# A change to a kernel

A Trainium2 kernel in raw Bass. Each change is traced through the code before it is run; then its result is given, and at the end why.

## The reference

~~~python
import numpy as np
import jax
import jax.numpy as jnp
def _softmax(x, axis=-1):
    return jax.nn.softmax(x, axis=axis)
def _gelu(x):
    return jax.nn.gelu(x, approximate=True)
def _silu(x):
    return jax.nn.silu(x)
def _sigmoid(x):
    return jax.nn.sigmoid(x)
def _layernorm(x, axis=-1, eps=1e-05):
    m = jnp.mean(x, axis=axis, keepdims=True)
    v = jnp.var(x, axis=axis, keepdims=True)
    return (x - m) / jnp.sqrt(v + eps)
def _scatter_add(tgt, idx, src, axis=0):
    return tgt.at[idx].add(src)
def _segment_sum(src, seg, n):
    return jax.ops.segment_sum(src, seg, n)
kernel_name = 'mk_rec_standalone_d1_rec_r8_6679c5'
def setup_inputs(seed: int=0):
    np.random.seed(seed)
    _w = jnp.asarray
    def _rec_inputs():
        import jax
        import jax.numpy as jnp
        _rk = jax.random.key(seed)
        r_x = 0.00021031 + 1.00007 * jax.random.normal(jax.random.fold_in(_rk, 1), (2048, 64, 128), jnp.float32)
        return r_x
    r_x = _rec_inputs()
    def _L0_rec_setup():
        import jax, jax.numpy as jnp
        import numpy as np
        NUM_FEATURES = 64
        _IU, _JU = np.triu_indices(NUM_FEATURES, k=1)
        key = jax.random.key(seed)
        x = jax.random.normal(key, (512, NUM_FEATURES, 128), dtype=jnp.float32)
        return {'x': x}
    _L0_rec_all = _L0_rec_setup()
    _L0_rec_in = {k: v for k, v in _L0_rec_all.items() if k in ()}
    del _L0_rec_all
    return {'r_x': r_x}
def reference(r_x):
    import jax
    import jax.numpy as jnp
    def _L0_rec_ref(x):
        import jax, jax.numpy as jnp
        import numpy as np
        NUM_FEATURES = 64
        _IU, _JU = np.triu_indices(NUM_FEATURES, k=1)
        gram = jnp.einsum('bfd,bgd->bfg', x, x)
        return gram[:, _IU, _JU]
    y = _L0_rec_ref(r_x)
    return y
_drawn_inputs = setup_inputs
def setup_inputs(seed=0):
    import zlib
    import numpy as np
    out = dict(_drawn_inputs(seed))
    spreads = {}
    factors = {}
    for name, (base, spread) in spreads.items():
        noise = np.random.default_rng([zlib.crc32(name.encode()), seed]).standard_normal(out[name].shape)
        drawn = base * np.exp(spread * noise) if base else spread * noise
        out[name] = jnp.asarray(drawn.astype(out[name].dtype))
    for name, factor in factors.items():
        out[name] = (out[name] * factor).astype(out[name].dtype)
    return out
~~~

## The kernel

This version passes the check below.

~~~python
def build(nc, x, out):
    import concourse.bass as bass
    import concourse.mybir as mybir
    from contextlib import ExitStack
    fp32 = mybir.dt.float32
    ALU = mybir.AluOpType
    P = 128
    BLK = 32
    B, F, D = x.shape
    NOUT = out.shape[1]
    HF = F // 2
    FPP = 8
    UB = P * FPP // F
    HP = P // 2
    UNITS = B // UB
    PAIRS = UB // 2
    GU = BLK // PAIRS
    GROUPS = UNITS // GU
    SG = 2
    SU = SG * GU
    STORES = GROUPS // SG
    XS, TS, XTS, GS, QS = 8, 4, 4, 4, 2
    BODY = QS * SU
    TURNS = UNITS // BODY
    BG = BODY // GU
    PBODY = 2 * GU
    STEP = TS // 2
    PTURNS = UNITS // PBODY
    assert BODY % XS == BODY % XTS == PBODY % XS == PBODY % XTS == PBODY % GS == 2 * PBODY % TS == 0
    assert PBODY % STEP == 0
    assert UNITS == TURNS * BODY == PTURNS * PBODY
    N0 = sum(F - 1 - i for i in range(HF))
    N1 = NOUT - N0
    SQ = HF * F + HF
    UPPER = [(0, i, 2) for i in range(0, HF - 2, 2)] + [(0, HF - 2, 1), (0, HF - 1, 1)]
    LOWER = [(1, i, 2) for i in range(0, HF - 2, 2)] + [(1, HF - 2, 1)]
    BOTH = [piece for pair in zip(UPPER, LOWER) for piece in pair] + [UPPER[-1]]
    NP = len(BOTH)
    STORE_AT = SU - 2
    x_units = x.rearrange("(u b) (g t) d -> u (b g) (t d)", b=UB, t=FPP)
    out_stores = out.rearrange("(s g b h) n -> s h b g n", g=SG, b=BLK, h=2)
    with ExitStack() as ctx:
        def sb(name, shape):
            return ctx.enter_context(nc.sbuf_tensor(name, shape, fp32))
        def sem(name):
            return ctx.enter_context(nc.semaphore(name))
        x_sb = sb("x_sb", [P, XS, FPP * D])
        xt_sb = sb("xt_sb", [P, XTS, UB * F])
        gram_sb = sb("gram_sb", [P, 2, F, BLK])
        square = sb("square", [P, QS, SG, SQ])
        upper = sb("upper", [P, QS, SG, N0])
        lower = sb("lower", [P, QS, SG, N1])
        ident = sb("ident", [P, P])
        xt_ps = ctx.enter_context(nc.psum_tensor("xt_ps", [P, TS, FPP, HP], fp32))
        gram_ps = ctx.enter_context(nc.psum_tensor("gram_ps", [P, GS, F, PAIRS], fp32))
        ident_zeroed = sem("ident_zeroed")
        ident_ready = sem("ident_ready")
        padded = sem("padded")
        loaded = [sem(f"loaded{s}") for s in range(XS)]
        begun = sem("begun")
        transposed = sem("transposed")
        moved = sem("moved")
        grams = sem("grams")
        evicted = sem("evicted")
        swapped = sem("swapped")
        packed = sem("packed")
        packed_up = sem("packed_up")
        packed_low = sem("packed_low")
        stored = [sem(f"stored{s}") for s in range(QS)]
        block = ctx.enter_context(nc.Block())
        def known(turn):
            return isinstance(turn, int)
        def turns(eng, body):
            body(0)
            with eng.Fori(1, TURNS) as turn:
                body(turn)
        def store_half(eng, turn, s, g0, g1, half):
            p0, rows, cols = ((0, upper, slice(0, N0)), (HF, lower, slice(N0, NOUT)))[half]
            for h in range(2):
                q0 = h * F + p0
                eng.dma_start(out_stores[turn * QS + s, h, :, g0:g1, cols],
                              rows[q0:q0 + BLK, s, g0:g1, :]).then_inc(stored[s], 16)
        def pack(eng, copy, done, before, s, g0, g1, pieces, apart):
            for n, (half, i, count) in enumerate(pieces):
                rows, j0 = ((upper, 0), (lower, HF))[half]
                if before is not None:
                    eng.wait_ge(done, before + n - apart + 1)
                elif n >= apart:
                    eng.wait_ge(done, n - apart + 1)
                width = F - 1 - j0 - i
                at = sum(F - 1 - j0 - r for r in range(i))
                start = (s * SG + g0) * SQ + (j0 + i + 1) * HF + i
                src = bass.AP(square[:, :, :, :].tensor, start,
                              [[QS * SG * SQ, P], [SQ, g1 - g0], [HF + 1, count], [HF, width]])
                dst = rows[:, s, g0:g1, at:at + count * width].rearrange("p a (r j) -> p a r j", r=count)
                copy(dst, src).then_inc(done, 1)
        @block.gpsimd
        def _(pool):
            nc.gpsimd.memset(ident[:, :], 0.0).then_inc(ident_zeroed, 1)
            pool.wait_ge(ident_zeroed, 1)
            nc.gpsimd.affine_select(out=ident[:, :], in_=ident[:, :], compare_op=ALU.not_equal, fill=1.0,
                                    base=0, pattern=[[-1, P]], channel_multiplier=1).then_inc(ident_ready, 1)
            pool.wait_ge(padded, 1)
            for n in range(STORES - 1):
                turn, s = n // QS, n % QS
                pool.wait_ge(swapped, (n + 1) * SG)
                if turn > 0:
                    pool.wait_ge(stored[s], turn * 64)
                pack(pool, nc.gpsimd.tensor_copy, packed, n * NP if n else None, s, 0, SG, BOTH, 2)
            pool.wait_ge(swapped, GROUPS - 1)
            pool.wait_ge(stored[QS - 1], (TURNS - 1) * 64)
            pack(pool, nc.gpsimd.tensor_copy, packed, (STORES - 1) * NP, QS - 1, 0, SG - 1, BOTH, 2)
        @block.sync
        def _(sp):
            def body(turn):
                for k in range(BODY):
                    if not (known(turn) and k < XS):
                        sp.wait_ge(transposed, 2 * (turn * BODY + k - XS + 1))
                    sp.dma_start(x_sb[:, k % XS, :], x_units[turn * BODY + k]).then_inc(loaded[k % XS], 16)
            turns(sp, body)
            t, s = TURNS - 1, QS - 1
            sp.wait_ge(packed, (STORES - 1) * NP)
            for half in range(2):
                store_half(sp, t, s - 1, 0, SG, half)
            sp.wait_ge(packed, STORES * NP)
            for half in range(2):
                store_half(sp, t, s, 0, SG - 1, half)
            sp.wait_ge(packed_low, len(LOWER))
            store_half(sp, t, s, SG - 1, SG, 1)
            sp.wait_ge(packed_up, len(UPPER))
            store_half(sp, t, s, SG - 1, SG, 0)
            for s in range(QS):
                sp.wait_ge(stored[s], 64 * (TURNS + (s == QS - 1)))
        @block.tensor
        def _(pe):
            def transpose_unit(turn, k):
                pe.wait_ge(loaded[k % XS], 16 * (turn * (PBODY // XS) + k // XS + 1))
                if not (known(turn) and turn * 2 * PBODY + 2 * k < TS):
                    pe.wait_ge(moved, turn * 2 * PBODY + 2 * k + 2 - TS)
                pe.sem_inc(begun, 1)
                for t in range(FPP):
                    for half in range(2):
                        p0 = half * HP
                        last = nc.tensor.transpose(xt_ps[:, (2 * k + half) % TS, t, :],
                                                   x_sb[p0:p0 + HP, k % XS, t * D:(t + 1) * D],
                                                   ident[p0:p0 + HP, p0:p0 + HP])
                        if t == FPP - 1:
                            last.then_inc(transposed, 1)
            def gram_unit(turn, k):
                pe.wait_ge(moved, 2 * (turn * PBODY + k + 1))
                if not (known(turn) and turn * PBODY + k < GS):
                    pe.wait_ge(evicted, turn * PBODY + k - GS + 1)
                for m in range(PAIRS):
                    for h in range(2):
                        xb = xt_sb[:, k % XTS, (2 * m + h) * F:(2 * m + h + 1) * F]
                        last = nc.tensor.matmul(gram_ps[h * F:(h + 1) * F, k % GS, :, m], xb, xb,
                                                start=True, stop=True)
                last.then_inc(grams, 1)
            def body(turn):
                for k0 in range(0, PBODY, STEP):
                    for k in range(k0, k0 + STEP):
                        transpose_unit(turn, k)
                    if not (known(turn) and turn * PBODY + k0 < STEP):
                        for k in range(k0 - STEP, k0):
                            gram_unit(turn, k)
            pe.wait_ge(ident_ready, 1)
            body(0)
            with pe.Fori(1, PTURNS) as turn:
                body(turn)
            for k in range(PBODY - STEP, PBODY):
                gram_unit(PTURNS - 1, k)
        @block.scalar
        def _(act):
            def move_half(turn, k, half):
                act.wait_ge(transposed, 2 * (turn * BODY + k) + half + 1)
                if half == 0 and not (known(turn) and turn * BODY + k < XTS):
                    act.wait_ge(grams, turn * BODY + k - XTS + 1)
                dst = xt_sb[:, k % XTS, half * HP * FPP:(half + 1) * HP * FPP].rearrange("d (c t) -> d c t", t=FPP)
                nc.scalar.copy(dst, xt_ps[:, (2 * k + half) % TS, :, :].rearrange("d t c -> d c t")).then_inc(moved, 1)
            def store(turn, s):
                act.wait_ge(packed, (turn * QS + s + 1) * NP)
                for half in range(2):
                    store_half(act, turn, s, 0, SG, half)
            def body(turn):
                for k in range(BODY):
                    for half in range(2):
                        move_half(turn, k, half)
                    if k % SU == STORE_AT and not (known(turn) and turn == 0):
                        store(turn - 1, k // SU)
            turns(act, body)
            act.wait_ge(padded, 1)
            act.wait_ge(swapped, GROUPS)
            act.wait_ge(stored[QS - 1], (TURNS - 1) * 64)
            pack(act, nc.scalar.copy, packed_low, None, QS - 1, SG - 1, SG, LOWER, 1)
        @block.vector
        def _(dve):
            nc.vector.memset(square[:, :, :, HF * F:SQ], 0.0).then_inc(padded, 1)
            def evict_unit(turn, k):
                dve.wait_ge(grams, turn * BODY + k + 1)
                g = k // GU
                if k % GU == 0 and not (known(turn) and turn * BG + g < 2):
                    dve.wait_ge(swapped, turn * BG + g - 1)
                m = k % GU * PAIRS
                nc.vector.tensor_copy(gram_sb[:, g % 2, :, m:m + PAIRS], gram_ps[:, k % GS, :, :]).then_inc(evicted, 1)
            def swap_group(turn, g):
                for u in range(GU):
                    evict_unit(turn, g * GU + u)
                dve.wait_ge(evicted, (turn * BG + g + 1) * GU)
                s, a = g // SG, g % SG
                if a == 0 and not (known(turn) and turn == 0):
                    dve.wait_ge(packed, (turn * QS + s - QS + 1) * NP)
                nc.vector.transpose(square[:, s, a, 0:HF * F].rearrange("p (j i) -> p j i", j=F),
                                    gram_sb[:, g % 2, :, :]).then_inc(swapped, 1)
            def body(turn):
                for g in range(BG):
                    swap_group(turn, g)
            body(0)
            with dve.Fori(1, TURNS) as turn:
                body(turn)
            dve.wait_ge(padded, 1)
            dve.wait_ge(swapped, GROUPS)
            dve.wait_ge(stored[QS - 1], (TURNS - 1) * 64)
            pack(dve, nc.vector.tensor_copy, packed_up, None, QS - 1, SG - 1, SG, UPPER, 1)
_IN = "r_x"
def kernel(**inputs):
    import numpy as np
    import concourse.bacc as bacc
    from concourse import mybir
    from concourse.bass_utils import run_bass_kernel_spmd
    a = np.ascontiguousarray(inputs[_IN])
    batches, features, _ = a.shape
    nc = bacc.Bacc("TRN2", target_bir_lowering=False, num_devices=1)
    x = nc.dram_tensor("x", a.shape, mybir.dt.float32, kind="ExternalInput").ap()
    out = nc.dram_tensor("out", (batches, features * (features - 1) // 2), mybir.dt.float32,
                         kind="ExternalOutput").ap()
    build(nc, x, out)
    r = run_bass_kernel_spmd(nc, [{"x": a}], core_ids=[0])
    return r.results[0]["out"]
~~~

## The check

Each version is built for the chip and then run in the instruction-level simulator with its race detector on. The run must end, and the outputs must be finite and agree with the reference within bounds. A version can fail by a data race, a semaphore race, a deadlock, NaN or inf, wrong values, a read of memory that it has not written, or a refusal by the build. The simulator fills memory that was never written with NaN and refuses most reads of bytes that still belong to an earlier tile. The race detector takes semaphore waits and drains, with what follows from them, as order. Queue order serves between TensorE's matmuls and transposes, except in the row-tile case below; on another engine it does not order a compute instruction's write after an earlier compute instruction's read, whatever the distance. It also counts as data races, when nothing orders them, two engines on one PSUM bank and 32-partition quadrant, reads included; two matmuls from different row tiles of one tiling mode into one bank and quadrant; and two Pool instructions in which different Q7 cores both read or both write the same 16 partitions, the cores being counted from each operand's start partition. A wait on an engine's compute instruction covers its earlier compute instructions. Most reads of SBUF or PSUM bytes last written under another tensor's name are refused, padding included.

## Change 1, to the kernel above

~~~diff
--- before.py
+++ after.py
@@ -19,11 +19,11 @@
     SG = 2
     SU = SG * GU
     STORES = GROUPS // SG
-    XS, TS, XTS, GS, QS = 8, 4, 4, 4, 2
+    XS, TS, XTS, GS, QS = 16, 4, 4, 4, 2
     BODY = QS * SU
     TURNS = UNITS // BODY
     BG = BODY // GU
-    PBODY = 2 * GU
+    PBODY = 4 * GU
     STEP = TS // 2
     PTURNS = UNITS // PBODY
     assert BODY % XS == BODY % XTS == PBODY % XS == PBODY % XTS == PBODY % GS == 2 * PBODY % TS == 0
@@ -112,16 +112,24 @@
             pack(pool, nc.gpsimd.tensor_copy, packed, (STORES - 1) * NP, QS - 1, 0, SG - 1, BOTH, 2)
         @block.sync
         def _(sp):
+            def store(turn, s):
+                sp.wait_ge(packed, (turn * QS + s + 1) * NP)
+                for half in range(2):
+                    store_half(sp, turn, s, 0, SG, half)
             def body(turn):
                 for k in range(BODY):
-                    if not (known(turn) and k < XS):
+                    if not (known(turn) and turn * BODY + k < XS):
                         sp.wait_ge(transposed, 2 * (turn * BODY + k - XS + 1))
                     sp.dma_start(x_sb[:, k % XS, :], x_units[turn * BODY + k]).then_inc(loaded[k % XS], 16)
-            turns(sp, body)
+                    if k % SU == STORE_AT and not (known(turn) and turn < 2):
+                        store(turn - 2, k // SU)
+            body(0)
+            body(1)
+            with sp.Fori(2, TURNS) as turn:
+                body(turn)
             t, s = TURNS - 1, QS - 1
-            sp.wait_ge(packed, (STORES - 1) * NP)
-            for half in range(2):
-                store_half(sp, t, s - 1, 0, SG, half)
+            for n in range(STORES - 4, STORES - 1):
+                store(n // QS, n % QS)
             sp.wait_ge(packed, STORES * NP)
             for half in range(2):
                 store_half(sp, t, s, 0, SG - 1, half)
@@ -177,16 +185,10 @@
                     act.wait_ge(grams, turn * BODY + k - XTS + 1)
                 dst = xt_sb[:, k % XTS, half * HP * FPP:(half + 1) * HP * FPP].rearrange("d (c t) -> d c t", t=FPP)
                 nc.scalar.copy(dst, xt_ps[:, (2 * k + half) % TS, :, :].rearrange("d t c -> d c t")).then_inc(moved, 1)
-            def store(turn, s):
-                act.wait_ge(packed, (turn * QS + s + 1) * NP)
-                for half in range(2):
-                    store_half(act, turn, s, 0, SG, half)
             def body(turn):
                 for k in range(BODY):
                     for half in range(2):
                         move_half(turn, k, half)
-                    if k % SU == STORE_AT and not (known(turn) and turn == 0):
-                        store(turn - 1, k // SU)
             turns(act, body)
             act.wait_ge(padded, 1)
             act.wait_ge(swapped, GROUPS)
~~~

### Trace

1. The hunks, in order.
- Constants: `XS` goes 8 to 16 (`x_sb`, `loaded`, their slot indices), and `PBODY` goes `2 * GU` to `4 * GU` (TensorE loop body, `PTURNS`).
- Sync: gains `store(turn, s)`, the load guard becomes `turn * BODY + k < XS`, the loop peels `body(0)` and `body(1)` then runs `Fori(2, TURNS)`, and stores are issued for `turn - 2`. The tail stores `range(STORES - 4, STORES - 1)`.
- Scalar: `store` and its call are removed, with the waits on `packed` inside it.

2. Constants by hand: UB = 16, UNITS = 128, PAIRS = 8, GU = 4, GROUPS = 32, SU = 8, STORES = 16, BODY = 16, TURNS = 8, BG = 4, STORE_AT = 6. New PBODY = 16 and PTURNS = 8. The asserts hold: 16 % 16, 16 % 4 and 32 % 4 are 0, 16 % 2 is 0, and 128 = 8·16 on both sides. TURNS = 8 leaves `Fori(2, TURNS)` six trips.

3. Does the larger `x_sb` fit? Bytes per partition: `x_sb` 16·1024·4 = 65536; `xt_sb` 16384; `gram_sb` 16384; `square` 2·2·2080·4 = 33280; `upper` 2·2·1520·4 = 24320; `lower` 2·2·496·4 = 7936; `ident` 512. The sum is 164352, about 160.5 KiB, against the roughly 208 KiB usable that the Trainium skill's SBUF page gives. Semaphores named are 12 singles, 16 `loaded` and 2 `stored`, 30 in all, against the 256 on the core, of which some are reserved. Space closes.

4. Loads and slot reuse. Body 0 has 16 + 0 guards true for k = 0..15, so units 0..15 fill slots 0..15 with no wait. In body 1 the guard `16 + k < 16` is false, so unit 16 + k waits `transposed` at 2·(k + 1): unit 16 waits for 2, which is both halves of unit 0, its slot's old tenant. In a middle trip, turn 4, k = 5, unit 69 waits 2·54 = 108, so units 0..53 are done; slot 5 last held unit 53. The last, unit 127, waits 224, so unit 111 is done. Had the old guard `known(turn) and k < XS` stayed, body 1 would have skipped every wait; the new guard avoids that.

5. Does the consumer count match? TensorE waits `16 * (turn * (PBODY // XS) + k // XS + 1)`, which is 16·(turn + 1) since 16 // 16 = 1 and k < 16. Slot k receives exactly one load per turn, so the count is the full one for that load. Could two loads on one `loaded` semaphore be in flight together, which the Trainium skill's DMA page warns against? Load u + 16 waits for unit u to be transposed, and that transpose came after the wait on load u. At most one is in flight.

6. TensorE body of 16 units. First trips: k0 = 0 skips grams, k0 = 2 runs grams 0 and 1. For turn ≥ 1, k0 = 0 runs `gram_unit(turn, -2)` and `-1`; `k % XTS` and `k % GS` give 2 and 3, the slots of units 16·turn − 2 and − 1. The waits are `moved` 2·(16·turn − 1) and `evicted` 16·turn − 5 for the first of those units, `moved` 32·turn and `evicted` 16·turn − 4 for the second, all right. After the loop, k = 14, 15 with turn 7 gives units 126 and 127. Transposes use slot `(2k + half) % 4`, continuous because 32 % 4 = 0; slot parity equals `half`, so one bank always meets the same row tile. Each slot of `xt_ps` and `gram_ps` is 2 KiB, one bank. The bank handshake through `moved` and `evicted` keeps its counts.

7. Which stores are issued? Sync turns 2..7 issue `store(turn - 2, 0)` at k = 6 and `store(turn - 2, 1)` at k = 14: turns 0..5, stores 0..11. The tail issues n = 12, 13, 14, that is (6,0), (6,1), (7,0). Store 15 follows in its old pieces. All 16 are written once. The parameter `s` of `store` is its own, so the outer `s` remains 1 for the later pieces. Register index at turn 2 is (2 − 2)·2 + s = 0 + s, and at turn 7 it is 10 + s: in bounds.

8. Does a store read complete rows? It waits `packed` at (2·turn + s + 1)·NP, the end of store 2·turn + s; for turn 0, s = 0 that is NP. Pool packs in sequence, so all earlier pieces are covered. In the tail, n = 14 waits 15·NP, the count the old tail used for it.

9. Can delaying stores by a turn deadlock the chain sync to `stored` to Pool to `packed` to VectorE to `evicted` to TensorE to sync? Pool's pack of (t, s) waits `stored[s]` at 64·t, so it needs store (t−1, s), issued in sync body t + 1. Take pack (1, 0): it needs store (0, 0), issued after load 38, which waits `transposed` 46, units 0..22. VectorE stops first at group 8 (units 32..35), which needs `packed` 3·NP, i.e. pack (1, 0). Groups 4 and 6 need only packs (0, 0) and (0, 1), which have no `stored` wait. So units up to 35 evict without any store, and unit 22 is reached freely.

10. Middle trip and the second slot. Swap of (t, 0) needs pack (t−1, 0), which needs store (t−2, 0). That store follows load 16t + 6, needing unit 16(t−1) + 6 transposed, ten units before turn t begins. For s = 1: store (t−2, 1) follows load 16t + 14, needing unit 16(t−1) + 14, while the blocked swap starts at units 16t + 8. In the other direction, sync waiting for `packed` of (t−2, 0) needs store (t−3, 0), already issued in body t − 1, and units through 16(t−2) + 7, long loaded. No cycle closes.

11. The tail. Pack 14 needs `stored[0]` at 448, seven stores: (6,0) is n = 12, issued earlier in the tail and waiting only 13·NP. Pack 15 needs `stored[1]` at 448, met after n = 13. ScalarE and VectorE wait for the same 448. Final totals: `stored[0]` 8·64 = 512; `stored[1]` 7·64 + 4·16 + 2·16 + 2·16 = 576 = 64·9. They agree with the last waits.

12. What went with the removed scalar block? ScalarE no longer waits on `packed`. Its moves depend on `transposed` and `grams` only, both kept. Its final pack writes `lower`, slot 1, g = 1, last written by Pool for store 13 and read by that store's DMA. `stored[1]` ≥ 448 follows Sync's `packed` wait and the DMA's full completion, so both are ordered before the write; VectorE's `upper` write follows by the same chain. `square` reads follow `swapped` and `padded`.

13. Can different stores confuse `stored[s]`? Store (t+1, s) waits for a pack that itself waited 64·(t+1), the whole of (t, s). Four DMAs share one semaphore within a store, yet only the full 64 is used. The later pieces of store 15 start after Pool has seen 448, so they cannot help meet that threshold.

14. Weighing: no fault was found. The riskiest new access is the reuse of `upper` and `lower` rows while stores lag two turns; Pool's `pool.wait_ge(stored[s], turn * 64)` closes it, and the ten-unit slack in step 10 keeps that wait from closing a cycle. The forecast is a pass.

Verdict before the run: it passes the check (chance of passing: 91 in 100).

### Result

The version passed the check. It also gave the right result on a Trainium2 chip.

## Why change 1 passed

A near version failed with a data race:

~~~text
RaceCondition: Single-core race (core 0)
WRITE(x_sb) without proper synchronization with prior op READ(x_sb) which is PE instruction #1, but this WRITE is only synchronized with PE instructions through #0. The current op is SDMA packets on HWDGE queue of SP (qSPDynamicHW) engines 0,1,2,3,4,5,6,7,8,9,10,11,12,13,14,15 (#16 on engine 0).
Prior Instruction I-1460 :  PE Matmult out=[dt.float32@xt_ps_set:[[2048, 128], [1, 64]]] in=[dt.float32@ident_set:[[128, 64], [1, 64]], dt.float32@x_sb_set:[[16384, 64], [1, 128]]] start_tensor_calc=True stop_tensor_calc=True is_transpose=True tile_size=(64, 128) tile_position=(0, 0) 
[cut]
~~~

From that version to this one:

~~~diff
--- before.py
+++ after.py
@@ -119,5 +119,5 @@
             def body(turn):
                 for k in range(BODY):
-                    if not (known(turn) and k < XS):
+                    if not (known(turn) and turn * BODY + k < XS):
                         sp.wait_ge(transposed, 2 * (turn * BODY + k - XS + 1))
                     sp.dma_start(x_sb[:, k % XS, :], x_units[turn * BODY + k]).then_inc(loaded[k % XS], 16)
~~~

The place where this could most easily break is the reuse of `x_sb`. With `XS = 16` and BODY = 16, turn 0 fills all sixteen slots and the peeled `body(1)` is the first to overwrite one. Its turn is a Python int, so a guard that looks only at `k` against `XS` would treat it as another first turn.

The line that keeps it right is `if not (known(turn) and turn * BODY + k < XS):`. Unit 16 fails that test and runs `sp.wait_ge(transposed, 2 * (turn * BODY + k - XS + 1))` with value 2, both halves of unit 0. Each later load likewise waits for its slot's last tenant.

The near version differs only there: `known(turn) and k < XS` is true for all of `body(1)`, so units 16 to 31 load without a wait. Its message names a WRITE of `x_sb` from the SP queue against PE instruction #1, a transpose reading `x_sb`, with synchronization only "through #0". The pair is likely unit 16's load and unit 0's first transpose. The rule, from the message and the check, is that a write must be ordered after another engine's earlier read, here by a wait that covers it.

The stores lagging two turns also hold: `pool.wait_ge(stored[s], turn * 64)` protects the row buffers, and no cycle closes.

The trace in hindsight. Step 4 decided it. It ran `body(1)` with the new guard, found unit 16 waiting `transposed` at 2, and said that under the old guard body 1 "would have skipped every wait", which is the fault the near version's message reports. Step 14 ranked the lagging row stores as the riskiest access; the near run shows the `x_sb` guard was at least as exposed.

The result settles, for these runs, the doubt of steps 9 to 11 about a cycle through `stored`, `packed` and `transposed`, and shows that the buffers of step 3 fit. The right result on a chip is reported separately from the simulator pass.

To carry over. When a buffer's depth grows to the loop body's length and a second turn is peeled as a Python int, check that the guard which skips the reuse wait tests the global unit index, not the index within the turn.
